# A change to a kernel

A Trainium2 kernel in Tile. Each change is traced through the code before it is run; then its result is given, and at the end why.

## The inputs

From the reference program:

~~~python
kernel_name = 'mk_flamingo_gated_d2_seqx_r4_3c956f'
~~~

The reference program's inputs, by name, type and shape:

~~~text
x: float32 [4, 512, 512]
ctx_1024: float32 [4, 512, 256]
g_xattn: float32 [2]
g_ffn: float32 [2]
L0_xattn_in_proj_w: float32 [512, 256]
L0_xattn_conv_w: float32 [512, 4]
L0_xattn_conv_b: float32 [512]
L0_xattn_x_proj_w: float32 [48, 512]
L0_xattn_dt_proj_w: float32 [512, 16]
L0_xattn_dt_proj_b: float32 [512]
L0_xattn_A_log: float32 [512, 16]
L0_xattn_D: float32 [512]
L0_ffn_gate_w: float32 [2048, 512]
L0_ffn_gate_b: float32 [2048]
L0_ffn_val_w: float32 [2048, 512]
L0_ffn_val_b: float32 [2048]
L0_ffn_out_w: float32 [512, 2048]
L0_ffn_out_b: float32 [512]
L1_xattn_Wq: float32 [512, 2048]
L1_xattn_Wk: float32 [256, 2048]
L1_xattn_Wv: float32 [256, 2048]
L1_xattn_Wo: float32 [2048, 512]
L1_xattn_gq: float32 [128]
L1_xattn_gk: float32 [128]
L1_ffn_gate_up_proj: float32 [4, 512, 1024]
L1_ffn_down_proj: float32 [4, 512, 512]
~~~

## The kernel

This version passes the check below. Parts that the changes do not touch are left out, as marked.

~~~python
from contextlib import ExitStack
from itertools import chain
import numpy as np
import concourse.bacc as bacc
import concourse.bass as bass
import concourse.tile as tile
from concourse import mybir
from concourse._compat import with_exitstack
from concourse.bass_utils import run_bass_kernel_spmd
from concourse.masks import make_identity
F32 = mybir.dt.float32
F16 = mybir.dt.float16
BF16 = mybir.dt.bfloat16
F8 = mybir.dt.float8e4
U32 = mybir.dt.uint32
AF = mybir.ActivationFunctionType
ALU = mybir.AluOpType
AX = mybir.AxisListType
PSUM = bass.MemoryType.PSUM
DRAM = bass.MemoryType.DRAM
P = 128
B = 4
L = 512
T = 4
DM = 256
DI = 512
DS = 16
DR = 16
DC = 4
HID = 2048
NH = 16
HD = 128
HG = 4
NG = NH // HG
EI = 512
EPS = 1e-5
MAGIC = 12582912.0
PS = 4096.0
XS = 512.0
QS = 2.0**-11
KS = 1024.0
DVE_OF_8 = (0, 1, 2, 4, 5, 6)
MIDS = {"g": 6, "v": 6, "t": 4, "q": 2, "n": 1, "x": 1, "y": 2}
STAGE = (-1, 1, 3)
EARLY = 1
STAGE_E = 0
LAST = ("pav", "peg")
BACK = 200
PR = 3
WO = 4
KT = 3
WQ = 2
BIG = 4
PT = 3
MT = 0
AV = 4
VB = 2
WB = 5
ATAG = {"ps": "s"}
ABUF = {"m": 3, "s": 2}
LO_POOL = {(b, h, 1) for b in range(3) for h in range(9, 16)}
HL = 2
PRE = 1
LEAD_S = 12
LEAD_B = 7
@with_exitstack
def flamingo_kernel(
    ctx: ExitStack,
    tc: tile.TileContext,
    x, ctxn, ctxT, g_xattn, g_ffn,
    in_projT, conv_w, conv_b, x_projT, dt_projT, dt_b, A_log, D,
    gate_wT, gate_b, val_wT, val_b, out_wT, out_b,
    Wq, Wk, Wv, Wo, gq, gk, gate_up, down,
    out,
):
    nc = tc.nc
    const = ctx.enter_context(tc.tile_pool(name="const", bufs=1))
    xpool = ctx.enter_context(tc.tile_pool(name="xpool", bufs=1))
    small = ctx.enter_context(tc.tile_pool(name="small", bufs=4))
    big = ctx.enter_context(tc.tile_pool(name="big", bufs=BIG))
    mid = ctx.enter_context(tc.tile_pool(name="mid", bufs=1))
    ctxp = ctx.enter_context(tc.tile_pool(name="ctxp", bufs=2))
    dram = ctx.enter_context(tc.tile_pool(name="dram", bufs=1, space=DRAM))
    pss = ctx.enter_context(tc.tile_pool(name="pss", bufs=3, space=PSUM))
    def psum(pool, name, tag="m", bufs=None):
        if tag == "a":
            role = name.rstrip("_0123456789")
            if role in LAST and (role in ("peg", "peu", "ped") or name[len(role)] == "3"):
                return pss.tile([P, 512], F32, tag="m", name=name)
            tag = ATAG.get(role, "m")
            bufs = ABUF[tag]
        kw = {} if bufs is None else {"bufs": bufs}
        return pool.tile([P, 512], F32, tag=tag, name=name, **kw)
    def ap(name):
        return psum(psa, name, "a")
    wider = {}
    def bigt(shape, dtype, name):
        return big.tile(shape, dtype, tag="big", name=name)
    def midt(shape, dtype, name, tag):
        if tag in wider:
            pool, bufs = wider[tag]
            return pool.tile(shape, dtype, tag=f"m{tag}", name=name, bufs=bufs)
        return mid.tile(shape, dtype, tag=tag, name=name, bufs=MIDS[tag])
    def sm(n, tag, name, bufs=4):
        return small.tile([P, n], F32, tag=tag, name=name, bufs=bufs)
    ident = const.tile([P, P], F32, name="ident")
    make_identity(nc, ident)
    ones = const.tile([P, P], F32, name="ones")
    nc.vector.memset(ones, 1.0)
    magic = const.tile([P, 1], F32, name="magic")
    nc.vector.memset(magic, MAGIC)
    nmagic = const.tile([P, 1], F32, name="nmagic")
    nc.vector.memset(nmagic, -MAGIC)
    mhalf = const.tile([P, 16], F32, name="mhalf")
    nc.vector.memset(mhalf, -0.5)
    phalf = const.tile([P, 1], F32, name="phalf")
    nc.vector.memset(phalf, 0.5)
    x_sb = [None] * B
    def load_x(b):
        x_sb[b] = xpool.tile([P, T, L], F32, tag="x", name=f"x{b}", bufs=2)
        nc.sync.dma_start(x_sb[b], x[b].rearrange("(p t) f -> p t f", t=T))
    def rsqrt(res, arg):
        nc.gpsimd.tensor_tensor(res, arg, mhalf[:, : arg.shape[1]], ALU.pow)
    def pool_mult(out, a, b):
        nc.gpsimd.tensor_tensor(out, a, b, ALU.mult)
    def row_stats(xr, name, gain=1.0, res=None):
        st = sm(6, f"bst{name[0]}", f"bst{name}", 2)
        nc.vector.bn_stats(st, xr)
        mv = sm(2, f"mv{name[0]}", f"mv{name}")
        nc.vector.bn_aggr(mv, st)
        var = sm(1, f"var{name[0]}", f"var{name}")
        nc.vector.tensor_scalar(var, mv[:, 1:2], EPS, gain**-2, ALU.add, ALU.mult)
        if res is None:
            res = sm(2, f"rst{name[0]}", f"rst{name}")
        rsqrt(res[:, 0:1], var)
        nc.vector.scalar_tensor_tensor(res[:, 1:2], mv[:, 0:1], -1.0, res[:, 0:1], ALU.mult, ALU.mult)
        return res
    def normed(xr, stats, name, tag="v"):
        xn = midt([P, L], F32, f"xn{name}", tag)
        nc.scalar.activation(xn, xr, AF.Identity, bias=stats[:, 1:2], scale=stats[:, 0:1])
        return xn
    def pow2(sq, name, pool=const, tag=None, bufs=1):
        S = pool.tile([P, 2], F32, tag=tag or f"S{name}", name=f"S{name}", bufs=bufs)
        c = sm(1, "p2c", f"p2c{name}")
        nc.vector.tensor_scalar(c, sq, 1e-11, None, ALU.max)
        nc.gpsimd.tensor_tensor(c, c, phalf, ALU.pow)
        nc.vector.tensor_scalar(
            c.bitcast(U32), c.bitcast(U32), 0x7F800000, None, ALU.bitwise_and
        )
        nc.vector.tensor_scalar(S[:, 0:1], c, 2.0**-12, None, ALU.mult)
        nc.vector.reciprocal(S[:, 1:2], S[:, 0:1])
        return S
    def total_pow2(tot, pool, name):
        n = tot.shape[1]
        ps = psum(pool, f"frobps{name}")
        nc.tensor.matmul(ps[:, :n], ones, tot, start=True, stop=True)
        if n == 1:
            return pow2(ps[:, 0:1], name)
        s = sm(1, "ftot", f"ftot{name}")
        nc.vector.tensor_reduce(s, ps[:, :n], AX.X, ALU.add)
        return pow2(s, name)
    def frobenius(w, junk, pool, name):
        tot = sm(1, "frob", f"frob{name}")
        nc.scalar.activation(junk, w, AF.Square, accum_out=tot)
        return total_pow2(tot, pool, name)
    def split(w, hi, lo, S):
        nc.scalar.activation(hi, w, AF.Copy, scale=S)
        nc.vector.scalar_tensor_tensor(lo, w, S, hi, ALU.mult, ALU.subtract)
    def mm3(ps, pairs, first=True, last=True):
        n = 3 * len(pairs)
        i = 0
        for lh, ll, rh, rl in pairs:
            for l, r in ((lh, rh), (lh, rl), (ll, rh)):
                nc.tensor.matmul(ps, l, r, start=first and i == 0, stop=last and i == n - 1)
                i += 1
    wq_d, wk_d, wo_d = [], [], []
    Sq, Sk, Sv, So, ceq = [], [], [], [], []
    def raw_load(name, src):
        raw = bigt([P, src.shape[1] * src.shape[2]], F32, f"raw{name}")
        nc.sync.dma_start(raw.rearrange("p (a b) -> p a b", a=src.shape[1]), src)
        return raw
    def staged(name, src, n, ps_pool, raw=None):
        w = src.shape[1] * src.shape[2]
        if raw is None:
            raw = raw_load(name, src)
        hl = bigt([P, 2 * w], F16, f"hl{name}")
        v = hl.rearrange("p (n s m) -> p n s m", n=n, s=2)
        pieces = [
            (raw[:, j * 512 : (j + 1) * 512], *(v[:, j, s] if n > 1 else v[:, 0, s, j * 512 : (j + 1) * 512] for s in range(2)))
            for j in range(w // 512)
        ]
        tot = sm(4, "stot", f"stot{name}", 2)
        for j, (r, hi, lo) in enumerate(pieces):
            nc.scalar.activation(hi, r, AF.Square, accum_out=tot[:, j : j + 1])
        S = total_pow2(tot[:, : len(pieces)], ps_pool, name)
        for r, hi, lo in pieces:
            split(r, hi, lo, S[:, 1:2])
        d = dram.tile([P, 2 * w], F16, name=f"d{name}")
        nc.sync.dma_start(d, hl)
        return d, S
    def stage_attention_weights(hg, ps_pool):
        cols = slice(hg * 512, (hg + 1) * 512)
        d, S = staged(f"wq{hg}", Wq[hg], HG, ps_pool)
        wq_d.append(d)
        Sq.append(S)
        d, S = staged(f"wk{hg}", Wk[:, cols].rearrange("(k p) c -> p k c", p=P), 1, ps_pool)
        wk_d.append(d)
        Sk.append(S)
        d, S = staged(f"wo{hg}", Wo[cols, :].rearrange("(h p) f -> p h f", p=P), HG, ps_pool)
        wo_d.append(d)
        So.append(S)
        c = const.tile([P, 1], F32, name=f"ceq{hg}")
        nc.vector.tensor_scalar(c, Sq[hg][:, 1:2], XS * QS * (HD * EPS) ** 0.5, None, ALU.mult)
        nc.vector.tensor_tensor(c, c, c, ALU.mult)
        ceq.append(c)
    wv_d = []
    v_d = [[dram.tile([P, T, 1024], F16, name=f"vd{b}{hg}") for hg in range(NG)] for b in range(PRE)]
    def values_of(b, hg, wv, ps_tile, v_tile):
        for c in range(T):
            rows = slice(c * P, (c + 1) * P)
            ps = ps_tile(f"pw{b}{hg}{c}")
            mm3(ps, [(cT[b][:, 0, k, rows], cT[b][:, 1, k, rows], wv[:, 0, k], wv[:, 1, k]) for k in range(2)])
            v = v_tile([P, 2, 512], F16, f"v{b}{hg}{c}")
            split(ps, v[:, 0], v[:, 1], QS)
            yield v
    def first_values(pool, ps_tile):
        for hg in range(NG):
            raw = pool.tile([P, 2, 512], F32, tag="rv", name=f"rawv{hg}", bufs=2)
            nc.sync.dma_start(raw, Wv[:, hg * 512 : (hg + 1) * 512].rearrange("(k p) c -> p k c", p=P))
            wv = pool.tile([P, 2, 2, 512], F16, tag="wv", name=f"wv{hg}", bufs=2)
            S = frobenius(raw, wv[:, 0], psv, f"wv{hg}")
            split(raw, wv[:, 0], wv[:, 1], S[:, 1:2])
            Sv.append(S)
            wv_d.append(dram.tile([P, 2048], F16, name=f"dwv{hg}"))
            nc.sync.dma_start(wv_d[hg], wv.rearrange("p s k c -> p (s k c)"))
            for b in range(PRE):
                for c, v in enumerate(
                    values_of(b, hg, wv, ps_tile, lambda s, d, n: pool.tile(s, d, tag="v", name=f"o{n}", bufs=VB))
                ):
                    nc.sync.dma_start(v_d[b][hg][:, c, :], v.rearrange("p s c -> p (s c)"))
    gamma_w = const.tile([P, 3], F32, name="gamma_w")
    w3_d = []
    def ternary(pool, ps_pool, pieces, shape, col, by_pool=False):
        tot = sm(4, "wtot", f"wtot{col}")
        ws = []
        for i in range(4):
            w = pool.tile(shape, F32, tag="w", name=f"wst{col}{i}", bufs=WB)
            nc.sync.dma_start(w, pieces[i])
            ws.append(w if len(shape) == 2 else w.rearrange("p c f -> p (c f)"))
        for i in range(4):
            junk = pool.tile([P, 2048], BF16, tag="junk", name=f"wjunk{col}{i}", bufs=1)
            nc.scalar.activation(junk, ws[i], AF.Abs, accum_out=tot[:, i : i + 1])
            yield
        tot1 = sm(1, "wtot1", f"wtot1{col}")
        nc.vector.tensor_reduce(tot1, tot, AX.X, ALU.add)
        ps = psum(ps_pool, f"wps{col}")
        nc.tensor.matmul(ps[:, 0:1], ones, tot1, start=True, stop=True)
        gw = gamma_w[:, col : col + 1]
        nc.vector.tensor_scalar(gw, ps[:, 0:1], 1.0 / (4 * P * HID), EPS, ALU.mult, ALU.max)
        rg = sm(1, "wrg", f"wrg{col}")
        nc.vector.reciprocal(rg, gw)
        d = dram.tile([P, 4, 2048], F8, name=f"w3d{col}")
        w3_d.append(d)
        for i in range(4):
            w = ws[i]
            if by_pool:
                nc.gpsimd.tensor_scalar(w, w, rg, MAGIC, ALU.mult, ALU.add)
            else:
                nc.scalar.activation(w, w, AF.Identity, bias=magic, scale=rg)
                yield
            w8 = pool.tile([P, 2048], F8, tag="w8", name=f"w8{col}{i}", bufs=2)
            nc.scalar.activation(w8, w, AF.Sign, bias=nmagic, saturate=False)
            nc.sync.dma_start(d[:, i, :], w8)
            yield
    cT = [None] * B
    Sc = [None] * B
    def context(b, raw_tile, junk_tile, ps_pool):
        cn = raw_tile([P, T, DM], F32, f"cn{b}")
        nc.sync.dma_start(cn, ctxn[b].rearrange("(t p) d -> p t d", p=P))
        raw = raw_tile([P, 2, L], F32, f"craw{b}")
        nc.sync.dma_start(raw, ctxT[b].rearrange("(k p) l -> p k l", p=P))
        css = sm(T, "css", f"css{b}")
        junk = junk_tile([P, T, DM], F32, f"cjunk{b}")
# ... lines 284 to 286 left out
        nc.vector.tensor_reduce(cmx, css, AX.X, ALU.max)
        ps = psum(ps_pool, f"cmxT{b}")
        nc.tensor.transpose(ps[0:1, 0:P], cmx, ident)
        row = small.tile([1, 1], F32, tag="cmx1", name=f"cmx1{b}")
        nc.vector.tensor_reduce(row, ps[0:1, 0:P], AX.X, ALU.max)
        ps = psum(ps_pool, f"cmxb{b}")
        nc.tensor.matmul(ps[:, 0:1], ones[0:1, :], row, start=True, stop=True)
        Sc[b] = pow2(ps[:, 0:1], f"c{b}")
        cT[b] = ctxp.tile([P, 2, 2, L], F16, tag="cT", name=f"cT{b}")
        split(raw, cT[b][:, 0], cT[b][:, 1], Sc[b][:, 1:2])
    context(0, bigt, bigt, pss)
    inp = const.tile([P, 2, 2, T * P], F16, name="inp")
    raw = bigt([P, 2, T * P], F32, "inpraw")
# ... lines 300 to 302 left out
    xpr = const.tile([P, T, DR + 2 * DS], F32, name="xpr")
    nc.sync.dma_start(xpr, x_projT.rearrange("(p t) k -> p t k", t=T))
    cw = const.tile([P, T, DC], F32, name="cw")
    nc.sync.dma_start(cw, conv_w.rearrange("(p t) c -> p t c", t=T))
    cb = const.tile([P, T], F32, name="cb")
    nc.sync.dma_start(cb, conv_b.rearrange("(p t) -> p t", t=T))
    nc.vector.tensor_scalar(cb, cb, 0.5, None, ALU.mult)
    dtb = const.tile([P, T], F32, name="dtb")
    nc.sync.dma_start(dtb, dt_b.rearrange("(p t) -> p t", t=T))
    dsk = const.tile([P, T], F32, name="dsk")
    nc.sync.dma_start(dsk, D.rearrange("(p t) -> p t", t=T))
    A = const.tile([P, T, DS], F32, name="A")
# ... lines 315 to 318 left out
    gates = const.tile([P, 4], F32, name="gates")
    nc.sync.dma_start(gates[:, 0:2], g_xattn.partition_broadcast(P))
    nc.sync.dma_start(gates[:, 2:4], g_ffn.partition_broadcast(P))
    tg = const.tile([P, 4], F32, name="tg")
    nc.scalar.activation(tg, gates, AF.Tanh)
    gqk = const.tile([P, 1], F32, name="gqk")
    gk1 = const.tile([P, 1], F32, name="gk1")
# ... lines 326 to 328 left out
    gq2 = const.tile([P, 1], F32, name="gq2")
# ... lines 330 to 332 left out
    Sg = pow2(gps[:, 0:1], "g")
    gqs = const.tile([P, 1], F32, name="gqs")
    nc.vector.tensor_scalar(gqs, gqk, Sg[:, 1:2], QS * 2.0**-13, ALU.mult, ALU.mult)
    gfac = const.tile([P, 1], F32, name="gfac")
    nc.vector.tensor_scalar(gfac, Sg[:, 1:2], KS * 2.0**-13, None, ALU.mult)
    nc.vector.tensor_tensor(gfac, gfac, gfac, ALU.mult)
    def transposed(pool, src, name, g=None):
        ps = psum(pool, name).rearrange("p (t e) -> p t e", t=T)
        for t, s in enumerate(src):
            nc.tensor.transpose(ps[:, t, :], s[:, g::T], ident)
        return ps[:, : len(src), :]
    def scan(b, of_8=DVE_OF_8, G=2, y_tile=lambda name: psum(pss, name), between=lambda n, ins: None):
        xt = x_sb[b]
        cwb = small.tile([P, T, DC], F32, tag="cwb", name=f"cwb{b}")
# ... lines 347 to 371 left out
        bd = dram.tile([2 * DS, L], F32, tag="bd", name=f"bd{b}", bufs=2)
# ... lines 373 to 396 left out
        sz_d = dram.tile([P, T, L], F32, tag="szd", name=f"szd{b}", bufs=2)
        def silu_z(t):
            w = normed(xt[:, t, :], row_stats(xt[:, t, :], f"z{b}{t}", 0.5), f"z{b}{t}")
            th = midt([P, L], F32, f"zth{b}{t}", "t")
            nc.scalar.activation(th, w, AF.Tanh)
            nc.vector.scalar_tensor_tensor(w, th, 1.0, w, ALU.add, ALU.mult)
            return w
        for t0 in range(0, T, G):
            gs = T // G
            ys = [y_tile(f"py{b}{t0}{i}").rearrange("p (g t e) -> p g t e", g=gs, t=G) for i in range(G)]
            def add(src, t, first, last):
                for g in range(T):
                    nc.tensor.matmul(
                        ys[g // gs][:, g % gs, t, :], src[:, g::T], ident, is_transpose=True,
                        start=first and t == 0 and g % gs == 0, stop=last, skip_group_check=True,
                    )
# ... lines 413 to 443 left out
            for g in range(T):
                if g % gs == 0:
                    acc = midt([P, gs, G, P], F32, f"acc{b}{t0}{g}", "t")
                    nc.scalar.copy(acc, ys[g // gs])
                ps = transposed(pss, szs[:G], f"psz{b}{t0}{g}", g)
                a = acc[:, g % gs]
                nc.vector.tensor_tensor(a, a, ps, ALU.mult)
                xv = xt[:, g, :].rearrange("q (p e) -> q p e", e=T)[:, :, t0 : t0 + G]
                nc.vector.scalar_tensor_tensor(
                    xv, a.rearrange("q e p -> q p e"), tg[:, 0:1], xv, ALU.mult, ALU.add
                )
    ob = const.tile([P, L], F32, name="ob")
    nc.sync.dma_start(ob, out_b.partition_broadcast(P))
    nc.vector.tensor_scalar(ob, ob, tg[:, 2:3], None, ALU.mult)
    def scales(a, name, gain):
        m = sm(1, "qm", f"qm{name}")
        nc.vector.tensor_reduce(m, a, AX.X, ALU.max, apply_absolute_value=True)
        nc.vector.tensor_scalar(m, m, gain * EPS, None, ALU.max)
        up = sm(1, "qup", f"qup{name}")
        nc.vector.reciprocal(up, m)
        nc.vector.tensor_scalar(up, up, 127.0, None, ALU.mult)
        dn = sm(1, "qdn", f"qdn{name}")
        nc.vector.tensor_scalar(dn, m, 1.0 / (127.0 * gain), None, ALU.mult)
        return up, dn
    def bitnet(b, w_tile=bigt, ps_tile=lambda name: psum(pss, name), biases=None):
        xt = x_sb[b]
        w3 = []
        for i in range(3):
            w = w_tile([P, 4, 2048], F8, f"w3{b}{i}")
            nc.sync.dma_start(w, w3_d[i])
            w3.append(w)
        wg, wv, wo = w3
        wo = wo.rearrange("p a (c f) -> p (a c) f", f=L)
        def quantised(t):
            nm = f"{b}{t}"
            xn = normed(xt[:, t, :], row_stats(xt[:, t, :], f"f{nm}"), f"f{nm}", "n")
            up, dn = scales(xn, f"x{nm}", 1.0)
            nc.vector.tensor_scalar(xn, xn, up, MAGIC, ALU.mult, ALU.add)
            xq = midt([P, L], BF16, f"xq{nm}", "x")
            nc.vector.tensor_scalar(xq, xn, MAGIC, 127.0, ALU.subtract, ALU.min)
            xqT = midt([P, T, P], BF16, f"xqT{nm}", "y")
            nc.sync.dma_start_transpose(xqT, xq)
            sgv = sm(2, "sgv", f"sgv{nm}")
            nc.vector.tensor_scalar(sgv, gamma_w[:, 0:2], dn, None, ALU.mult)
            return xqT, sgv
        def hidden(t, xqT, sgv):
            nm = f"{b}{t}"
            hs = []
            mx = sm(4, "hmx", f"hmx{nm}")
            for n in range(4):
                cols = slice(n * 512, (n + 1) * 512)
                pg = psum(pss, f"pg{nm}{n}")
                for k in range(T):
                    nc.tensor.matmul(pg, xqT[:, k, :], wg[:, k, cols], start=k == 0, stop=k == T - 1)
                g = midt([P, 512], F32, f"g{nm}{n}", "g")
                if biases is None:
                    nc.sync.dma_start(g, gate_b[cols].partition_broadcast(P))
                gb = g if biases is None else biases[0][:, cols]
                nc.vector.scalar_tensor_tensor(g, pg, sgv[:, 0:1], gb, ALU.mult, ALU.add)
                th = midt([P, 512], F32, f"gth{nm}{n}", "t")
                nc.scalar.activation(th, g, AF.Tanh, scale=0.5)
                pv = ps_tile(f"pv{nm}{n}")
                for k in range(T):
                    nc.tensor.matmul(pv, xqT[:, k, :], wv[:, k, cols], start=k == 0, stop=k == T - 1)
                v = midt([P, 512], F32, f"gv{nm}{n}", "v")
                if biases is None:
                    nc.sync.dma_start(v, val_b[cols].partition_broadcast(P))
                vb = v if biases is None else biases[1][:, cols]
                nc.vector.scalar_tensor_tensor(v, pv, sgv[:, 1:2], vb, ALU.mult, ALU.add)
                pool_mult(g, g, v)
                nc.vector.scalar_tensor_tensor(g, th, 1.0, g, ALU.add, ALU.mult)
                nc.vector.tensor_reduce(mx[:, n : n + 1], g, AX.X, ALU.max, apply_absolute_value=True)
                hs.append(g)
            return hs, mx
        def project(t, hs, mx):
            nm = f"{b}{t}"
            up2, dn2 = scales(mx, f"h{nm}", 2.0)
            po = ps_tile(f"po{nm}")
            for i in range(2):
                hq = midt([P, 2, 512], BF16, f"hq{nm}{i}", "q")
                for j in range(2):
                    h = hs[2 * i + j]
                    nc.scalar.activation(h, h, AF.Identity, bias=magic, scale=up2)
                    nc.vector.tensor_scalar(hq[:, j], h, MAGIC, 127.0, ALU.subtract, ALU.min)
                hqT = midt([P, 8, P], BF16, f"hqT{nm}{i}", "q")
                nc.sync.dma_start_transpose(hqT, hq.rearrange("p j c -> p (j c)"))
                for k in range(8):
                    nc.tensor.matmul(po, hqT[:, k, :], wo[:, 8 * i + k, :], start=i + k == 0, stop=i == 1 and k == 7)
            so = sm(1, "so", f"so{nm}")
            nc.vector.tensor_scalar(so, dn2, gamma_w[:, 2:3], tg[:, 2:3], ALU.mult, ALU.mult)
            xr = xt[:, t, :]
            nc.gpsimd.tensor_tensor(xr, xr, ob, ALU.add)
            nc.vector.scalar_tensor_tensor(xr, po, so, xr, ALU.mult, ALU.add)
        qs = [quantised(0), quantised(1)]
        h = hidden(0, *qs[0])
        for t in range(T):
            if t + 2 < T:
                qs.append(quantised(t + 2))
            nxt = hidden(t + 1, *qs[t + 1]) if t + 1 < T else None
            project(t, *h)
            h = nxt
    def split_normed(xr, stats, hl, cols, name):
        xn = normed(xr, stats, name)
        xs = midt([P, 2, L], F16, f"xs{name}", "q")
        nc.scalar.copy(xs[:, 0], xn)
        nc.gpsimd.tensor_tensor(xs[:, 1], xn, xs[:, 0], ALU.subtract)
        if isinstance(hl, list):
            for s in range(2):
                nc.sync.dma_start_transpose(hl[s][:, :, cols], xs[:, s])
            return
        nc.sync.dma_start_transpose(
            hl[:, :, :, cols].rearrange("p s k r -> p (s k) r"), xs.rearrange("p s f -> p (s f)")
        )
    def attention(b):
        xt = x_sb[b]
        c_ = cT[b]
        xnTs = []
        def prepare():
            xnT = at.tile([P, 2, T, L], F16, tag="xnT", name=f"axnT{b}", bufs=1)
            xnTs.append(xnT)
            for t in range(T):
                xr = xt[:, t, :]
                split_normed(
                    xr, row_stats(xr, f"a{b}{t}", XS), xnT, slice(t * P, (t + 1) * P), f"a{b}{t}"
                )
        kns, vals, kqs, probs = [None] * NG, [None] * NG, [None] * NH, [None] * NH
        scs, nmxs = [None] * T, [None] * 2
        def keys(hg, ps_tile=ap):
            nm = f"{b}{hg}"
            wk = ak.tile([P, 2, 2, 512], F16, tag="wk", name=f"wk{nm}", bufs=1)
# ... lines 574 to 580 left out
            for pair in range(2):
                kTs.append(ak.tile([P, T, 2, 2, P], F16, tag="kT", name=f"kT{nm}{pair}", bufs=KT))
            kns[hg] = kTs
            for c in range(T):
                rows = slice(c * P, (c + 1) * P)
                ps = ps_tile(f"pk{nm}{c}")
                mm3(ps, [(c_[:, 0, k, rows], c_[:, 1, k, rows], wk[:, 0, k], wk[:, 1, k]) for k in range(2)])
                sq = ak.tile([P, L], F32, tag="sq", name=f"ksq{nm}{c}", bufs=2)
                ssk = sm(HG, "ssk", f"ssk{nm}{c}")
                for h in range(HG):
                    cols = slice(h * HD, (h + 1) * HD)
                    nc.scalar.activation(
                        sq[:, cols], ps[:, cols], AF.Square, accum_out=ssk[:, h : h + 1]
                    )
                nc.vector.tensor_scalar(ssk, ssk, 1.0 / (HD * KS * KS), sck, ALU.mult, ALU.add)
# ... lines 596 to 601 left out
                ks = ak.tile([P, 2, 2, 2 * HD], F16, tag="ks", name=f"ks{nm}{c}", bufs=2)
# ... lines 603 to 610 left out
        def values(hg):
            def v_tile(shape, dtype, name):
                return at.tile(shape, dtype, tag="v", name=name, bufs=AV)
            if b < PRE:
                vals[hg] = []
                for c in range(T):
                    v = v_tile([P, 2, 512], F16, f"v{b}{hg}{c}")
                    nc.sync.dma_start(v.rearrange("p s c -> p (s c)"), v_d[b][hg][:, c, :])
                    vals[hg].append(v)
            else:
                wv = ak.tile([P, 2, 2, 512], F16, tag="wk", name=f"wv{b}{hg}", bufs=1)
                nc.sync.dma_start(wv.rearrange("p s k c -> p (s k c)"), wv_d[hg])
                vals[hg] = list(values_of(b, hg, wv, ap, v_tile))
        def queries(i):
            hg, h = divmod(i, HG)
            hn = f"{b}{hg}{h}"
            wq = at.tile([P, 2, T, HD], F16, tag="wq", name=f"wq{hn}", bufs=WQ)
            nc.sync.dma_start(wq.rearrange("p s k c -> p (s k c)"), wq_d[hg][:, h * 1024 : (h + 1) * 1024])
            ps = ap(f"pq{hn}")
            xnT = xnTs[0]
            mm3(ps, [(wq[:, 0, k], wq[:, 1, k], xnT[:, 0, k], xnT[:, 1, k]) for k in range(T)])
            sq = ak.tile([P, L], F32, tag="sq", name=f"sq{hn}", bufs=2)
            qT = at.tile([P, 2, L], F16, tag="qT", name=f"qT{hn}", bufs=2)
# ... lines 634 to 636 left out
        def query_norms(i):
            hg, h = divmod(i, HG)
            hn = f"{b}{hg}{h}"
            sq = kqs[i][2]
            ps = ap(f"psq{hn}")
            for c in range(T):
                nc.tensor.matmul(
                    ps[:, c : c + 1], sq[:, c * P : (c + 1) * P], ones[:, 0:1],
                    start=True, stop=True,
                )
            ssq = sm(T, "ssq", f"ssq{hn}")
            nc.vector.tensor_scalar(ssq, ps[:, 0:T], ceq[hg], gfac, ALU.add, ALU.mult)
            rqs = sm(T, "rqs", f"rqs{hn}")
            rsqrt(rqs, ssq)
            kqs[i][2] = rqs
        def scores(i, c):
            kT, qT, _ = kqs[i]
            rows = slice(c * P, (c + 1) * P)
            ps = ap(f"ps{b}{i}_{c}")
            mm3(ps, [(qT[:, 0, rows], qT[:, 1, rows], kT[:, :, 0], kT[:, :, 1])])
            nmx = nmxs[i % 2]
            nc.vector.tensor_reduce(nmx[:, c : c + 1], ps, AX.X, ALU.max, negate=True)
            scs[c] = ps
        def softmax(i, c0):
            rqs = kqs[i][2]
            hn = f"{b}{i}_{c0}"
            two = slice(c0, c0 + 2)
            nmx = nmxs[i % 2]
            den = sm(2, "den", f"den{hn}")
            nc.vector.tensor_tensor(nmx[:, two], nmx[:, two], rqs[:, two], ALU.mult)
            prs = []
            for c in range(c0, c0 + 2):
                one = slice(c, c + 1)
                pr = at.tile([P, L], F32, tag="pr", name=f"pr{hn}{c}", bufs=PR)
                mark[0] = nc.scalar.activation(
                    pr, scs[c], AF.Exp, bias=nmx[:, one], scale=rqs[:, one],
                    accum_out=den[:, c - c0 : c - c0 + 1],
                ).ins
                prs.append(pr)
            nc.vector.tensor_scalar(den, den, 1.0 / PS, None, ALU.mult)
            nc.vector.reciprocal(den, den)
            hl = at.tile([P, 2, 2, L], F16, tag="hl", name=f"hl{hn}", bufs=HL)
            for c in range(2):
                one = slice(c, c + 1)
                if (b, i % NH, c) in LO_POOL:
                    nc.gpsimd.tensor_scalar(prs[c], prs[c], den[:, one], 1.0, ALU.mult, ALU.mult)
                    nc.scalar.copy(hl[:, c, 0], prs[c])
                    nc.gpsimd.tensor_tensor(hl[:, c, 1], prs[c], hl[:, c, 0], ALU.subtract)
                    continue
                nc.gpsimd.tensor_scalar(hl[:, c, 0], prs[c], den[:, one], 1.0, ALU.mult, ALU.mult)
                nc.vector.scalar_tensor_tensor(hl[:, c, 1], prs[c], den[:, one], hl[:, c, 0], ALU.mult, ALU.subtract)
            pT = at.tile([P, 2, 2, T, P], F16, tag="pT", name=f"pT{hn}", bufs=PT)
            nc.sync.dma_start_transpose(
                pT.rearrange("p c s k r -> p (c s k) r"), hl.rearrange("p c s k -> p (c s k)")
            )
            probs[i].append(pT)
        def weight(i, half, ps):
            hg, h = divmod(i, HG)
            cols = slice(h * HD, (h + 1) * HD)
            pT = probs[i][half]
            mm3(
                ps[:, half * 256 : (half + 1) * 256],
                [(v[:, 0, cols], v[:, 1, cols], pT[:, :, 0, k], pT[:, :, 1, k]) for k, v in enumerate(vals[hg])],
            )
        def weighted_sum(i, ps):
            o = at.tile([P, 2, L], F16, tag="oT", name=f"oT{b}{i}", bufs=4)
            split(ps, o[:, 0], o[:, 1], 1.0 / PS)
            return o
        def project(hg, os):
            nm = f"{b}{hg}"
            fo = sm(1, "fo", f"fo{nm}")
            nc.vector.tensor_scalar(fo, Sc[b][:, 0:1], Sv[hg][:, 0:1], 1.0 / QS, ALU.mult, ALU.mult)
            nc.vector.tensor_scalar(fo, fo, So[hg][:, 0:1], tg[:, 1:2], ALU.mult, ALU.mult)
            wos = []
            for h in range(HG):
                wo = at.tile([P, 2, 512], F16, tag="wo", name=f"wo{nm}{h}", bufs=WO)
                nc.sync.dma_start(wo.rearrange("p s c -> p (s c)"), wo_d[hg][:, h * 1024 : (h + 1) * 1024])
                wos.append(wo)
            for t in range(T):
                rows = slice(t * P, (t + 1) * P)
                ps = ap(f"pwo{nm}{t}")
                mm3(ps, [(os[h][:, 0, rows], os[h][:, 1, rows], wos[h][:, 0], wos[h][:, 1]) for h in range(HG)])
                xr = xt[:, t, :]
                nc.vector.scalar_tensor_tensor(xr, ps, fo, xr, ALU.mult, ALU.add)
        os = []
        def step(i, phase):
            hg, h = divmod(i, HG)
            if phase == 0:
                if h == 0:
                    if i == 0:
                        prepare()
                    if kns[hg] is None:
                        keys(hg)
                    if b < PRE:
                        values(hg)
                yield
                queries(i)
                yield
                query_norms(i)
            elif phase == 1:
                probs[i] = []
                nmxs[i % 2] = sm(T, "nmx", f"nmx{b}{i}")
                scores(i, 0)
                yield
                scores(i, 1)
                softmax(i, 0)
                yield
                scores(i, 2)
                yield
                scores(i, 3)
                softmax(i, 2)
            else:
                if h == 0 and b >= PRE:
                    values(hg)
                ps = ap(f"pav{b}{i}")
                for half in range(2):
                    weight(i, half, ps)
                    yield
                os.append(weighted_sum(i, ps))
                if h == HG - 1:
                    project(hg, os)
                    os.clear()
        return step, keys
    x_d = [dram.tile([P, T, L], F32, name=f"xd{b}") for b in range(B)]
    estats = [None] * B
    e_raw, e_d, e_S = {}, {}, {}
    def expert_weights(t, i):
        src = gate_up[t][:, i * EI : (i + 1) * EI] if i < 2 else down[t]
        return src.rearrange("(k p) c -> p k c", p=P)
    def stage_expert(t, i):
        e_d[t, i], e_S[t, i] = staged(f"e{t}{i}", expert_weights(t, i), 1, pss, e_raw.pop((t, i)))
    def experts(at):
        for t in range(T):
            ws = []
            for i in range(3):
                w = bigt([P, 2, T, EI], F16, f"gw{t}{i}")
                nc.sync.dma_start(w.rearrange("p s k c -> p (s k c)"), e_d[t, i])
                ws.append(w)
            wg, wu, wd = ws
            Sg, Su, Sd = (e_S[t, i] for i in range(3))
            fg = sm(1, "efg", f"efg{t}")
            nc.vector.tensor_scalar(fg, Sg[:, 0:1], 1.0 / XS, None, ALU.mult)
            fu = sm(1, "efu", f"efu{t}")
            nc.vector.tensor_scalar(fu, Sg[:, 1:2], 2.0**-20 / XS, None, ALU.mult)
            fd = sm(1, "efd", f"efd{t}")
            nc.vector.tensor_scalar(fd, Sg[:, 0:1], Su[:, 0:1], 2.0**20, ALU.mult, ALU.mult)
            nc.vector.tensor_scalar(fd, fd, Sd[:, 0:1], tg[:, 3:4], ALU.mult, ALU.mult)
            if t % 2 == 0:
                whole = at.tile([P, 2, T, L], F16, tag="xnT", name=f"exT{t}", bufs=1)
                xT = [whole[:, 0], whole[:, 1]]
            else:
                xT = [at.tile([P, T, L], F16, tag="hl", name=f"exT{t}{s}", bufs=HL) for s in range(2)]
                whole = xT
            xrs = []
            for b in range(B):
                if b == B - 1:
                    xr = x_sb[b][:, t : t + 1, :]
                else:
                    xr = midt([P, 1, L], F32, f"exr{t}{b}", "g")
                    nc.sync.dma_start(xr[:, 0, :], x_d[b][:, t, :])
                split_normed(xr[:, 0, :], estats[b][t], whole, slice(b * P, (b + 1) * P), f"e{t}{b}")
                xrs.append(xr)
            its = [at.tile([P, 2, 2, L], F16, tag="pT", name=f"it{t}{i}", bufs=PT) for i in range(2)]
            for rows in (slice(0, 384), slice(384, 512)) if t == 0 else (slice(0, 512),):
                n = rows.stop - rows.start
                for i in range(T):
                    nm = f"{t}{i}{rows.start}"
                    cols = slice(i * P, (i + 1) * P)
                    pg = ap(f"peg{nm}")[:, :n]
                    mm3(pg, [(wg[:, 0, k, cols], wg[:, 1, k, cols], xT[0][:, k, rows], xT[1][:, k, rows]) for k in range(T)])
                    g = midt([P, n], F32, f"eg{nm}", "v")
                    nc.scalar.activation(g, pg, AF.Silu, scale=fg)
                    pu = ap(f"peu{nm}")[:, :n]
                    mm3(pu, [(wu[:, 0, k, cols], wu[:, 1, k, cols], xT[0][:, k, rows], xT[1][:, k, rows]) for k in range(T)])
                    nc.vector.scalar_tensor_tensor(g, pu, fu, g, ALU.mult, ALU.mult)
                    it = its[i // 2][:, i % 2]
                    nc.scalar.copy(it[:, 0, rows], g)
                    nc.vector.tensor_tensor(it[:, 1, rows], g, it[:, 0, rows], ALU.subtract)
            for b in range(B):
                ps = ap(f"ped{t}{b}")
                rows = slice(b * P, (b + 1) * P)
                mm3(ps, [(its[i // 2][:, i % 2, 0, rows], its[i // 2][:, i % 2, 1, rows], wd[:, 0, i], wd[:, 1, i]) for i in range(T)])
                xr = xrs[b][:, 0, :]
                nc.vector.scalar_tensor_tensor(xr, ps, fd, xr, ALU.mult, ALU.add)
                nc.sync.dma_start(out[b].rearrange("(p t) f -> p t f", t=T)[:, t, :], xr)
    steps = [None] * B
    mark = [None]
    ak = ctx.enter_context(tc.tile_pool(name="ak", bufs=1))
    with tc.tile_pool(name="pro", bufs=1) as pro, tc.tile_pool(name="psp", bufs=4, space=PSUM) as psp, tc.tile_pool(name="psv", bufs=1, space=PSUM) as psv:
        def wide(shape, dtype, name):
            return pro.tile(shape, dtype, tag="w", name=name, bufs=WB)
        def junk(shape, dtype, name):
            return pro.tile(shape, dtype, tag="junk", name=name, bufs=1)
        if MT:
            wider["t"] = pro, MT
        def iter_ps(name):
            return psum(psp, name, "mn"[int(name[-1]) % 2], 2)
        w3 = [
            ternary(pro, psv, [gate_wT[k * P : (k + 1) * P, :] for k in range(4)], [P, HID], 0, True),
            ternary(pro, psv, [val_wT[k * P : (k + 1) * P, :] for k in range(4)], [P, HID], 1),
            ternary(
                pro, psv,
                [out_wT[i * 512 : (i + 1) * 512, :].rearrange("(c p) f -> p c f", p=P) for i in range(4)],
                [P, T, L], 2, True,
            ),
        ]
        side = chain(*w3)
        def between(n, ins):
            if n < 0:
                for _ in range(4):
                    next(side)
            for _ in range(5 if n < 0 else 1):
                with tc.issue_after(ins):
                    next(side, None)
        scan(0, range(8), 4, iter_ps, between)
        wider.clear()
        for _ in side:
            pass
        biases = []
        for name, bias in (("gate", gate_b), ("val", val_b)):
            biases.append(wide([P, HID], F32, f"bias{name}"))
            nc.sync.dma_start(biases[-1], bias.partition_broadcast(P))
        context(1, wide, junk, psv)
# ... lines 860 to 862 left out
        step, keys = attention(0)
        steps[0] = step
        keys(0, lambda name: psum(psp, name, "m", 2))
        first_values(pro, lambda name: psum(psp, name, "m", 2))
    psa = ctx.enter_context(tc.tile_pool(name="psa", bufs=5, space=PSUM))
    at = ctx.enter_context(tc.tile_pool(name="at", bufs=1))
    def finish(b):
        if b < B - 1:
            nc.sync.dma_start(x_d[b], x_sb[b])
        estats[b] = [
            row_stats(x_sb[b][:, t, :], f"e{b}{t}", XS, const.tile([P, 2], F32, name=f"est{b}{t}"))
            for t in range(T)
        ]
    n = B * NH
    for i in range(-2, n):
        b2, h2 = divmod(i + 2, NH)
        ahead = (i + 2 + LEAD_S) // NH, (i + 2 + LEAD_S) % NH
        if ahead[1] == 0 and 0 < ahead[0] < B:
            load_x(ahead[0])
            if ahead[0] >= 2:
                context(ahead[0], bigt, bigt, pss)
            scan(ahead[0])
        ahead = (i + 2 + LEAD_B) // NH, (i + 2 + LEAD_B) % NH
        if ahead[1] == 0 and 0 < ahead[0] < B:
            bitnet(ahead[0])
        if h2 == 0 and 0 < b2 < B:
            steps[b2] = attention(b2)[0]
        q = steps[b2](h2, 0) if i + 2 < n else iter(())
        s = steps[(i + 1) // NH]((i + 1) % NH, 1) if 0 <= i + 1 < n else iter(())
        w = steps[i // NH](i % NH, 2) if i >= 0 else iter(())
        for g in (q, s, q, s, w, s, w, s, w, q):
            next(g, None)
        if i in STAGE:
            for hg, j in enumerate(STAGE):
                if j == i:
                    stage_attention_weights(hg + EARLY, pss)
        if i >= 0 and i % NH == NH - 1:
            finish(i // NH)
        j = i - (n - NH) - STAGE_E
        if 0 <= j < 3 * T:
            with tc.high_priority(offset=-BACK):
                stage_expert(*divmod(j, 3))
        j += 1
        if 0 <= j < 3 * T:
            e_raw[divmod(j, 3)] = raw_load("e%d%d" % divmod(j, 3), expert_weights(*divmod(j, 3)))
    experts(at)
def _arrays(i):
    def split(w):
        return w.T.reshape(-1, P, T).transpose(0, 2, 1)
    a = {
        "x": i["x"],
        "ctx": i["ctx_1024"],
        "ctxT": i["ctx_1024"].transpose(0, 2, 1),
        "g_xattn": i["g_xattn"],
        "g_ffn": i["g_ffn"],
        "in_projT": split(i["L0_xattn_in_proj_w"]),
        "conv_w": i["L0_xattn_conv_w"],
        "conv_b": i["L0_xattn_conv_b"],
        "x_projT": i["L0_xattn_x_proj_w"].T,
        "dt_projT": split(i["L0_xattn_dt_proj_w"]),
        "dt_b": i["L0_xattn_dt_proj_b"],
        "A_log": i["L0_xattn_A_log"],
        "D": i["L0_xattn_D"],
        "gate_wT": i["L0_ffn_gate_w"].T,
        "gate_b": i["L0_ffn_gate_b"],
        "val_wT": i["L0_ffn_val_w"].T,
        "val_b": i["L0_ffn_val_b"],
        "out_wT": i["L0_ffn_out_w"].T,
        "out_b": i["L0_ffn_out_b"],
        "Wq": i["L1_xattn_Wq"].reshape(T, P, NG, HG, HD).transpose(2, 1, 3, 0, 4).reshape(NG, P, HG * T, HD),
        "Wk": i["L1_xattn_Wk"],
        "Wv": i["L1_xattn_Wv"],
        "Wo": i["L1_xattn_Wo"],
        "gq": i["L1_xattn_gq"],
        "gk": i["L1_xattn_gk"],
        "gate_up": i["L1_ffn_gate_up_proj"],
        "down": i["L1_ffn_down_proj"],
    }
    return {k: np.ascontiguousarray(v) for k, v in a.items()}
def kernel(**inputs):
    arrays = _arrays({k: np.asarray(v) for k, v in inputs.items()})
    nc = bacc.Bacc("TRN2", target_bir_lowering=False, num_devices=1)
    args = [
        nc.dram_tensor(f"in_{k}", v.shape, mybir.dt.from_np(v.dtype), kind="ExternalInput").ap()
        for k, v in arrays.items()
    ]
    res = nc.dram_tensor("out_x", (B, L, L), F32, kind="ExternalOutput").ap()
    with tile.TileContext(nc, schedule_with_timeline_sim=True) as tc:
        flamingo_kernel(tc, *args, res)
    r = run_bass_kernel_spmd(nc, [{f"in_{k}": v for k, v in arrays.items()}], core_ids=[0])
    return r.results[0]["out_x"]
~~~

## The check

Each version is built for the chip and then run in the instruction-level simulator with its race detector on. The run must end, and the outputs must be finite and agree with the reference within bounds. A version can fail by a data race, a semaphore race, a deadlock, NaN or inf, wrong values, a read of memory that it has not written, or a refusal by the build. The simulator fills memory that was never written with NaN and refuses most reads of bytes that still belong to an earlier tile. Tile gives a tile its slot at its first write; tiles of one tag take their slots in the order in which the code first writes them, while other ready work may be reordered; a deadlock over slots is found when the kernel is built.

## Change 1, to the kernel above

~~~diff
--- before.py
+++ after.py
@@ -45,7 +45,7 @@
 EARLY = 1
 STAGE_E = 0
 LAST = ("pav", "peg")
-BACK = 200
+FILL = 3
 PR = 3
 WO = 4
 KT = 3
@@ -180,6 +180,13 @@
         nc.sync.dma_start(raw.rearrange("p (a b) -> p a b", a=src.shape[1]), src)
         return raw
     def staged(name, src, n, ps_pool, raw=None):
+        steps = staging(name, src, n, ps_pool, raw)
+        while True:
+            try:
+                next(steps)
+            except StopIteration as e:
+                return e.value
+    def staging(name, src, n, ps_pool, raw=None):
         w = src.shape[1] * src.shape[2]
         if raw is None:
             raw = raw_load(name, src)
@@ -192,9 +199,11 @@
         tot = sm(4, "stot", f"stot{name}", 2)
         for j, (r, hi, lo) in enumerate(pieces):
             nc.scalar.activation(hi, r, AF.Square, accum_out=tot[:, j : j + 1])
+            yield
         S = total_pow2(tot[:, : len(pieces)], ps_pool, name)
         for r, hi, lo in pieces:
             split(r, hi, lo, S[:, 1:2])
+            yield
         d = dram.tile([P, 2 * w], F16, name=f"d{name}")
         nc.sync.dma_start(d, hl)
         return d, S
@@ -673,6 +682,7 @@
                     accum_out=den[:, c - c0 : c - c0 + 1],
                 ).ins
                 prs.append(pr)
+            filler(mark[0])
             nc.vector.tensor_scalar(den, den, 1.0 / PS, None, ALU.mult)
             nc.vector.reciprocal(den, den)
             hl = at.tile([P, 2, 2, L], F16, tag="hl", name=f"hl{hn}", bufs=HL)
@@ -764,7 +774,7 @@
         src = gate_up[t][:, i * EI : (i + 1) * EI] if i < 2 else down[t]
         return src.rearrange("(k p) c -> p k c", p=P)
     def stage_expert(t, i):
-        e_d[t, i], e_S[t, i] = staged(f"e{t}{i}", expert_weights(t, i), 1, pss, e_raw.pop((t, i)))
+        e_d[t, i], e_S[t, i] = yield from staging(f"e{t}{i}", expert_weights(t, i), 1, pss, e_raw.pop((t, i)))
     def experts(at):
         for t in range(T):
             ws = []
@@ -821,6 +831,12 @@
                 nc.sync.dma_start(out[b].rearrange("(p t) f -> p t f", t=T)[:, t, :], xr)
     steps = [None] * B
     mark = [None]
+    fill = []
+    def filler(ins):
+        for _ in range(FILL):
+            with tc.issue_after(ins):
+                while fill and next(fill[0], fill) is fill:
+                    fill.pop(0)
     ak = ctx.enter_context(tc.tile_pool(name="ak", bufs=1))
     with tc.tile_pool(name="pro", bufs=1) as pro, tc.tile_pool(name="psp", bufs=4, space=PSUM) as psp, tc.tile_pool(name="psv", bufs=1, space=PSUM) as psv:
         def wide(shape, dtype, name):
@@ -900,11 +916,12 @@
             finish(i // NH)
         j = i - (n - NH) - STAGE_E
         if 0 <= j < 3 * T:
-            with tc.high_priority(offset=-BACK):
-                stage_expert(*divmod(j, 3))
+            fill.append(stage_expert(*divmod(j, 3)))
         j += 1
         if 0 <= j < 3 * T:
             e_raw[divmod(j, 3)] = raw_load("e%d%d" % divmod(j, 3), expert_weights(*divmod(j, 3)))
+    while fill:
+        filler(mark[0])
     experts(at)
 def _arrays(i):
     def split(w):
~~~

### Trace

1. The diff, hunk by hunk.
 - Constants: `BACK = 200` goes and `FILL = 3` comes.
 - `staged` becomes a driver that runs a generator to its end and returns `e.value`.
 - `staging` is the old body with a `yield` after each Square and after each split. It touches tag `big` (raw and `hl`), tags `stot`, `ftot` and `p2c`, and one `pss` bank.
 - `softmax` calls `filler(mark[0])` after its two Exp activations.
 - `stage_expert` becomes a generator through `yield from`.
 - `fill` and `filler` are new, with `tc.issue_after(ins)` around each step.
 - The main loop appends a generator instead of staging at once, the `raw_load` line stays, and a drain loop runs before `experts(at)`.

2. Does the `staged` driver still serve the attention weights? `next(steps)` is repeated until `StopIteration as e`, and `return d, S` arrives as `e.value`. Nothing is emitted between the yields, so the instruction sequence matches the old one. The local name `steps` shadows the outer list only inside `staged`. The line `return e.value` settles it.

3. How far does one `filler` call go? The line is `while fill and next(fill[0], fill) is fill: fill.pop(0)`. A yield gives `None`, which is not `fill`, so the loop stops after one step. An exhausted generator returns the default `fill`, is popped, and the next generator takes its first step in the same pass. One call therefore makes three steps.
 An expert weight has `src` of shape [128, 4, 512], so `w` = 2048 and there are 4 pieces: 4 Square yields plus 4 split yields, 8 steps per weight. The ninth `next` issues `nc.sync.dma_start(d, hl)`, returns, and runs straight into the next weight's first step. Weight k first writes `hl` at step 8k, counted from 0.

4. Are names and arguments ready when used? `filler` is first called in the main loop, after its definition. `mark[0]` is set by the Exp just before it. `e_raw.pop((t, i))` is evaluated at the generator's first `next`, and raw k is loaded one iteration before generator k is appended, so the key exists. `BACK` had a single use, which is removed. The drain loop ends once `fill` is empty, so `e_d` and `e_S` are complete before `experts`. No name fault here.

5. When do steps and loads happen? `n` = 64 and `NH` = 16, so `j = i - 48`. Raw k is loaded at the end of iteration i = 47 + k, and generator k is appended at i = 48 + k.
 The order `(q, s, q, s, w, s, w, s, w, q)` advances `s` four times, and `step` phase 1 calls `softmax(i, 0)` on the second advance and `softmax(i, 2)` on the fourth. That is 6 steps per iteration, starting at i = 49, since `fill` is still empty during i = 48. Step m falls in iteration 49 + floor(m / 6).
 Weight k thus starts in iteration 49 + floor(8k / 6), while one raw load is issued every iteration. Staging takes 8/6 of an iteration per weight, so the loads pull ahead. Is this lead bounded by the four slots of `big` (`BIG = 4`)?

6. First writes of tag `big`, in code order, by iteration:
 - i = 47: raw0. i = 48: raw1.
 - i = 49 (steps 0–5): hl0, then raw2.
 - i = 50 (6–11): hl1 at step 8, then raw3.
 - i = 51 (12–17): hl2 at step 16, then raw4.
 - i = 52 (18–23): no new hl, then raw5.
 - i = 53 (24–29): hl3, then raw6.
 - i = 54 (30–35): hl4 at step 32, then raw7.
 - i = 55 (36–41): hl5 at step 40, then raw8.
 - i = 56 (42–47): no new hl, then raw9.
 - i = 57 (48–53): hl6 at step 48, then raw10.
 In the old code the order was raw0, hl0, raw1, hl1 and so on, with `hl` of k written right before raw k+1, so at most one raw was outstanding beyond the weight being staged.

7. When is a slot freed? Raw k is read by its four Squares, `nc.scalar.activation(hi, r, AF.Square, ...)`, which write into `hl` of k, and by its four `split` calls. Raw k cannot be released before hl k owns a slot. hl k is released after its DMA to `d`.
 Slots by hand, all four equal in size; raw is 2048 F32 and `hl` is 4096 F16, 8 KiB each:
 - Before hl3: raw3, raw4 and raw5 are held, and hl3 takes the fourth after hl2's store. It proceeds.
 - raw6 takes raw3's slot once weight 3 is split; hl4 takes hl3's. Held: raw4, raw5, raw6, hl4.
 - raw7 takes raw4's and hl5 takes hl4's. Held: raw5, raw6, raw7, hl5.
 - raw8 takes raw5's slot. Held: raw6, raw7, raw8, hl5.
 - raw9 takes hl5's slot after its store. Held: raw6, raw7, raw8, raw9.
 - hl6 now needs a slot, and all four hold raws.

8. Can any of those four be released? raw6 needs the Squares that write hl6, and hl6 has no slot. raw7, raw8 and raw9 wait for hl7, hl8 and hl9, which come after hl6 in the same tag. Could the scheduler put hl6 ahead of raw9? First writes within one tag keep code order, and `raw_load` at i = 56 precedes step 48 at i = 57. Could another user of `big` free space? The last `bitnet` is emitted at i = 39 and `stage_attention_weights` runs at i = -1, 1 and 3; the expert weights `gw` come later still. Nothing breaks the circle: the wait is permanent.

9. A check of the step count, since the finding rests on it: could weight 6 start by i = 56? It would need 49 steps by the end of i = 56, and 8 iterations times 6 give 48, numbered 0–47. The filler of step 47 performs the last split of weight 5 and stops at its `yield`; even weight 5's store is emitted by the `next` that starts weight 6, at i = 57. That store sits ahead of hl6 in code but after raw9's load, and raw9's slot was taken to be hl5's. So the block is met one tile earlier: raw9 needs hl5's release, whose store is emitted afterwards. That store can still be scheduled as other ready work, so raw9 passes and the certain block remains hl6.

10. The remaining places. `stot` has 2 buffers and one weight in progress at a time, which suffices. `total_pow2` uses `pss` tag `m` with its own matmul, reduce and release inside one step. The `issue_after` edge points to an Exp emitted earlier, so it points backwards in code and closes no circle alone. No operand's engine or memory changes. Lines left out in `context`, `keys`, `queries` and `scan` do not touch this tag in iterations 47–57 as far as the printed calls show.

11. Weighing. Data paths and values are preserved by the restructuring. The one fault is the rate mismatch: one raw load per iteration against six of the eight steps needed. It fills all four `big` slots with raw6 to raw9 before hl6, independent of timing. The expected outcome is a deadlock over slots, reported while the kernel is being built.

Verdict before the run: it deadlocks (chance of passing: 4 in 100).

### Result

The version deadlocked.

~~~text
DeadlockException: Deadlock detected!
Tile exT0_18342 (needed by I-18350, InstDmaTransposeAnt from kernel.py::563) is waiting for a slot of tag 'xnT' of pool 'at' (bufs=1); all of that tag's slots are held by axnT3_15127.
Tile exr20_18932 (needed by I-18933, InstDMACopy from kernel.py::806) is waiting for a slot of tag 'g' of pool 'mid' (bufs=6); all of that tag's slots are held by exr00_18343, exr01_18351, exr02_18359, exr10_18698, exr11_18707, exr12_18716.
Tile xse02_18363 (needed by I-18364, InstTensorCopy from kernel.py::557) is waiting for a slot of tag 'q' of pool 'mid' (bufs=2); all of that tag's slots are held by xse00_18347, xse01_18355.
Tile wo330_18181 (needed by I-18182, InstDMACopy from kernel.py::723) is waiting for a slot of tag 'wo' of pool 'at' (bufs=4); all of that tag's slots are held by wo320_17684, wo321_17686, wo322_17688, wo323_17690.
Tile hle20_17246 (needed by I-17248, InstActivation from kernel.py::201) is waiting for a slot of tag 'big' of pool 'big' (bufs=4); all of that tag's slots are held by rawe20_16613, rawe21_16830, rawe22_17032, rawe30_17205.
Tile pT311_2_17541 (needed by I-17542, InstDmaTransposeAnt from kernel.py::699) is waiting for a slot of tag 'pT' of pool 'at' (bufs=3); all of that tag's slots are held by pT310_0_17258, pT310_2_17324, pT311_0_17488.
Tile pwo323_17734 (needed by I-17735, InstMatmult from kernel.py::174) is waiting for a slot of tag 'm' of pool 'psa' (bufs=3); all of that tag's slots are held by pwo320_17692, pwo321_17706, pwo322_17720.
Tile ps313_2_17873 (needed by I-17874, InstMatmult from kernel.py::174) is waiting for a slot of tag 's' of pool 'psa' (bufs=2); all of that tag's slots are held by ps313_0_17758, ps313_1_17783.
Tile hl312_2_17671 (needed by I-17672, InstTensorScalarPtr from kernel.py::696) is waiting for a slot of tag 'hl' of pool 'at' (bufs=2); all of that tag's slots are held by hl311_2_17536, hl312_0_17613.
[cut]
~~~

## Trying a fix

Steps 6 to 8 of the trace found this: hle20 is hl6, denied a slot of tag 'big' (bufs=4) by rawe20, rawe21, rawe22 and rawe30, raw6 to raw9. The repair must tie raw k+1 to staging, after hl k's first write.

~~~diff
--- before.py
+++ after.py
@@ -775,5 +775,11 @@
         return src.rearrange("(k p) c -> p k c", p=P)
     def stage_expert(t, i):
-        e_d[t, i], e_S[t, i] = yield from staging(f"e{t}{i}", expert_weights(t, i), 1, pss, e_raw.pop((t, i)))
+        stages = staging(f"e{t}{i}", expert_weights(t, i), 1, pss, e_raw.pop((t, i)))
+        next(stages)
+        k = 3 * t + i + 1
+        if k < 3 * T:
+            e_raw[divmod(k, 3)] = raw_load("e%d%d" % divmod(k, 3), expert_weights(*divmod(k, 3)))
+        yield
+        e_d[t, i], e_S[t, i] = yield from stages
     def experts(at):
         for t in range(T):
@@ -919,5 +925,5 @@
             fill.append(stage_expert(*divmod(j, 3)))
         j += 1
-        if 0 <= j < 3 * T:
+        if j == 0:
             e_raw[divmod(j, 3)] = raw_load("e%d%d" % divmod(j, 3), expert_weights(*divmod(j, 3)))
     while fill:
~~~

First writes become raw0, hl0, raw1, hl1 and so on. Raw k+2 can reuse raw k's slot, and hl k+2 can reuse hl k's after its store, all emitted earlier. Four slots suffice. Eight steps per weight and the drain loop remain, and no tile is added. The remaining risk is another fault hidden by the deadlock, in the interleaved schedule or at the hand-over to experts; none shows in the printed lines. Chance of passing: 90 in 100.

The patched version passed the check.

The pass confirms that binding raw k+1 to weight k's first staging step ends the slot circle; the patched version was not run on a chip. It cures the fault and adds no more order than that. `FILL = 3`, the split steps and the drain loop stay, and only loads further ahead than the next weight are given up. Both hunks were tested together, neither alone. The word "must" before the diff is too strong: by count, `FILL = 4` would run eight steps per iteration, one weight for each load, and would also end the circle.

## Why change 1 failed

The rule, stated with the check, is that tiles of one tag are first written in code order, so an `hl` cannot pass a raw written before it, even when that raw needs a later `hl` to be released. Before the change, `stage_expert` ran whole in one iteration, ahead of the next `raw_load`, so one load per iteration matched one weight staged.

On a chip. The build stops while the instructions are being ordered, so no program exists and nothing reaches a chip.

The trace in hindsight. Steps 5 to 8 decided it, and they hold. Step 9's words that "the block is met one tile earlier" are false, as its own last sentence admits: raw9 passes, since `rawe30` holds a slot. Step 10 set aside lines left out in `context`, `keys`, `queries` and `scan`; the patched version passed without touching them. Step 11's view that data paths and values are preserved fits the pass as well, since the outputs of the patched version agreed with the reference within the bounds.

To carry over. When staging is cut into pieces that are run as filler, compare pieces run per iteration with pieces made per iteration: if more pieces are made than run while the loads share a tag with the tiles that staging writes, list the tag's first writes in order and count when the loads alone fill its slots.
